# Value column sum moved from GpSimd into the first attention pass on VectorE, with the accumulator rehomed, the first pass's loop split around the partition sum, and the final denominator step reordered

A Trainium2 kernel in raw Bass, reviewed for correctness before it was run.

## The reference

~~~python
import numpy as np
import jax
import jax.numpy as jnp
def _softmax(x, axis=-1):
    return jax.nn.softmax(x, axis=axis)
def _gelu(x):
    return jax.nn.gelu(x, approximate=True)
def _silu(x):
    return jax.nn.silu(x)
def _sigmoid(x):
    return jax.nn.sigmoid(x)
def _layernorm(x, axis=-1, eps=1e-05):
    m = jnp.mean(x, axis=axis, keepdims=True)
    v = jnp.var(x, axis=axis, keepdims=True)
    return (x - m) / jnp.sqrt(v + eps)
def _scatter_add(tgt, idx, src, axis=0):
    return tgt.at[idx].add(src)
def _segment_sum(src, seg, n):
    return jax.ops.segment_sum(src, seg, n)
kernel_name = 'mk_adj_resnorm_d1_adj_r2_ecdd06'
def setup_inputs(seed: int=0):
    np.random.seed(seed)
    _w = jnp.asarray
    def _rec_inputs():
        import jax
        import jax.numpy as jnp
        _gk = jax.random.key(seed)
        x = 7.22e-05 + 1 * jax.random.normal(jax.random.fold_in(_gk, 1), (4096, 512), jnp.float32)
        _w = (1.0 + jnp.arange(4096, dtype=jnp.float32)) ** (-0.5)
        _w = _w / _w.mean()
        _pij = jnp.clip(0.000488281 * _w[:, None] * _w[None, :], 0.0, 1.0)
        _a = jax.random.uniform(jax.random.fold_in(_gk, 2), (4096, 4096)) < _pij
        _af = _a.astype(jnp.float32)
        adj = _af
        return (x, adj)
    x, adj = _rec_inputs()
    def _L0_gnn_setup():
        import jax, jax.numpy as jnp
        import numpy as np
        N = 4096
        D = 512
        key = jax.random.key(seed)
        ks = jax.random.split(key, 13)
        w_scale = 1.0 / np.sqrt(D)
        inp = {'query': jax.random.normal(ks[0], (N, D), dtype=jnp.float32), 'key': jax.random.normal(ks[1], (N, D), dtype=jnp.float32), 'value': jax.random.normal(ks[2], (N, D), dtype=jnp.float32), 'adj_matrix': jax.random.randint(ks[3], (N, N), 0, 2).astype(jnp.float32), 'Wq': jax.random.normal(ks[4], (D, D), dtype=jnp.float32) * w_scale, 'bq': jax.random.normal(ks[5], (D,), dtype=jnp.float32) * 0.01, 'Wk': jax.random.normal(ks[6], (D, D), dtype=jnp.float32) * w_scale, 'bk': jax.random.normal(ks[7], (D,), dtype=jnp.float32) * 0.01, 'Wv': jax.random.normal(ks[8], (D, D), dtype=jnp.float32) * w_scale, 'bv': jax.random.normal(ks[9], (D,), dtype=jnp.float32) * 0.01, 'Wm': jax.random.normal(ks[10], (D, D), dtype=jnp.float32) * w_scale, 'bm': jax.random.normal(ks[11], (D,), dtype=jnp.float32) * 0.01}
        return inp
    _L0_gnn_all = _L0_gnn_setup()
    _L0_gnn_in = {k: v for k, v in _L0_gnn_all.items() if k in ('key', 'value', 'Wq', 'bq', 'Wk', 'bk', 'Wv', 'bv', 'Wm', 'bm')}
    del _L0_gnn_all
    return {'x': x, 'adj': adj, 'L0_gnn_key': _L0_gnn_in['key'], 'L0_gnn_value': _L0_gnn_in['value'], 'L0_gnn_Wq': _L0_gnn_in['Wq'], 'L0_gnn_bq': _L0_gnn_in['bq'], 'L0_gnn_Wk': _L0_gnn_in['Wk'], 'L0_gnn_bk': _L0_gnn_in['bk'], 'L0_gnn_Wv': _L0_gnn_in['Wv'], 'L0_gnn_bv': _L0_gnn_in['bv'], 'L0_gnn_Wm': _L0_gnn_in['Wm'], 'L0_gnn_bm': _L0_gnn_in['bm']}
def reference(x, adj, L0_gnn_key, L0_gnn_value, L0_gnn_Wq, L0_gnn_bq, L0_gnn_Wk, L0_gnn_bk, L0_gnn_Wv, L0_gnn_bv, L0_gnn_Wm, L0_gnn_bm):
    import jax
    import jax.numpy as jnp
    def _L0_gnn_ref(query, key, value, adj_matrix, Wq, bq, Wk, bk, Wv, bv, Wm, bm):
        import jax, jax.numpy as jnp
        import numpy as np
        N = 4096
        D = 512
        q = query @ Wq.T + bq
        k = key @ Wk.T + bk
        v = value @ Wv.T + bv
        scale = q.shape[0] ** 0.5
        scores = jnp.einsum('nd,md->nm', q, k) / scale
        adj_scores = scores * adj_matrix
        adj_scores = jnp.where(jnp.abs(adj_scores) < 1e-05, -1000000000.0, adj_scores)
        prob = jax.nn.softmax(adj_scores, axis=-1)
        x = jnp.einsum('nm,md->nd', prob, v)
        return x @ Wm.T + bm
    x = _layernorm(x + _L0_gnn_ref(x, L0_gnn_key, L0_gnn_value, adj, L0_gnn_Wq, L0_gnn_bq, L0_gnn_Wk, L0_gnn_bk, L0_gnn_Wv, L0_gnn_bv, L0_gnn_Wm, L0_gnn_bm), axis=-1)
    return x
_drawn_inputs = setup_inputs
def setup_inputs(seed=0):
    import zlib
    import numpy as np
    out = dict(_drawn_inputs(seed))
    spreads = {}
    factors = {'L0_gnn_bq': 61.364, 'L0_gnn_bk': 64.0, 'L0_gnn_bv': 6.99, 'L0_gnn_bm': 6.509}
    for name, (base, spread) in spreads.items():
        noise = np.random.default_rng([zlib.crc32(name.encode()), seed]).standard_normal(out[name].shape)
        drawn = base * np.exp(spread * noise) if base else spread * noise
        out[name] = jnp.asarray(drawn.astype(out[name].dtype))
    for name, factor in factors.items():
        out[name] = (out[name] * factor).astype(out[name].dtype)
    return out
~~~

## The kernel before

This version passed the check below.

Parts that the change does not touch are left out, as marked.

~~~python
from contextlib import ExitStack, contextmanager
import concourse.bass as bass
from concourse import mybir
F32 = mybir.dt.float32
BF16 = mybir.dt.bfloat16
I32 = mybir.dt.int32
ALU = mybir.AluOpType
ACT = mybir.ActivationFunctionType
AX_X = mybir.AxisListType.X
P = 128
N = 4096
D = 512
DC = D // P
T = N // P
HT = T // 2
G8 = P // HT
GK = N // G8
CH = 3
SLOTS = CH * P
GS = SLOTS // G8
SPC = P // G8
MAXR = -(-GK // GS)
NB = N // 512
HALVES = 2 * T
KV = 3
INV_SCALE = 1.0 / float(N) ** 0.5
MASKED = -1e9
TINY = 1e-5
C_ID = 0
C_DESC = C_ID + P
C_GRP = C_DESC + GK
C_SEL = C_GRP + P
C_BK = C_SEL + HT
C_BA = C_BK + 1
C_THR = C_BA + T
C_NEG = C_THR + MAXR - 1
C_EPS = C_NEG + 1
C_B = C_EPS + 1
C_ALL = C_B + 3 * DC
@contextmanager
def strided(eng, start, stop, step):
    with eng.Fori(0, (stop - start) // step) as m:
        yield m * step + start
def build(nc, adj_tiles, adj_cols, kv_rows, value, x, xT, wq, wk, wv, wmT, bm, consts, out):
    with ExitStack() as ctx:
        def sb(name, shape, dt=F32):
            return ctx.enter_context(nc.sbuf_tensor(name, shape, dt))
        def sem(name):
            return ctx.enter_context(nc.semaphore(name))
        bank = [ctx.enter_context(nc.psum_tensor(f"bank{i}", [P, 512], F32)) for i in range(8)]
# ... lines 51 to 56 left out
        G = sb("G", [P, DC, D])
# ... lines 58 to 65 left out
        denom = sb("denom", [P, T])
        small = sb("small", [P, 64])
        rounds_i = sb("rounds_i", [1, 1], I32)
        O = sb("O", [P, T, D])
        o_flat = O[:, :, :].rearrange("p t d -> p (t d)")
        adj_buf = [o_flat[:, i * 2048:(i + 1) * 2048] for i in range(4)]
        joined = [o_flat[:, 8192 + i * 1024:8192 + (i + 1) * 1024].bitcast(BF16) for i in range(2)]
        xT_buf = [o_flat[:, 10240 + i * 2048:10240 + (i + 1) * 2048].rearrange("p (d n) -> p d n", d=DC)
                  for i in range(2)]
        v_buf = [o_flat[:, 14336 + i * 1024:14336 + (i + 1) * 1024] for i in range(2)]
        kv = sb("kv", [P, KV, CH, 2 * D])
        kv_flat = kv[:, :, :, :].rearrange("p b c d -> p (b c d)")
        w_left = kv_flat[:, 0:2048].rearrange("p (e d) -> p e d", e=DC)
        w_right = kv_flat[:, 2048:4096].rearrange("p (e d) -> p e d", e=DC)
        v_left = kv_flat[:, 5120:7168].rearrange("p (e d) -> p e d", e=DC)
        m_right = kv_flat[:, 7168:9216].rearrange("p (e d) -> p e d", e=DC)
        beta_row = kv_flat[0:1, 4096:4096 + D]
        bm_row = kv_flat[0:1, 4608:4608 + D]
        adj_g = sb("adj_g", [P, KV, CH, P])
        keyT = sb("keyT", [P, DC, SLOTS])
        keyT_flat = keyT[:, :, :].rearrange("p a s -> p (a s)")
        v_acc = keyT_flat[:, 0:2 * D]
        c_part = keyT_flat[:, 2 * D:3 * D]
        work = sb("work", [P, 2064])
        probT = work[:, 0:2 * SLOTS].rearrange("p (b s) -> p b s", b=2)
        score = work[:, 2 * SLOTS:3 * SLOTS]
        size = work[:, 3 * SLOTS:4 * SLOTS]
        q_tile = work[:, 4 * SLOTS:4 * SLOTS + D].rearrange("p (a r) -> p a r", a=DC)
        M = work[:, 0:DC * D].rearrange("p (a d) -> p a d", a=DC)
        u_col = work[:, 2048:2052]
        w_col = work[:, 2052:2056]
# ... lines 97 to 122 left out
        weights2_in = sem("weights2_in")
        bm_in = sem("bm_in")
        filled = sem("filled")
        prep_ps = sem("prep_ps")
        prep_sb = sem("prep_sb")
        adj_in = [sem(f"adj_in{i}") for i in range(4)]
        xT_in = [sem(f"xT_in{i}") for i in range(2)]
        v_in = [sem(f"v_in{i}") for i in range(2)]
        v_added = sem("v_added")
        joined_sb = sem("joined_sb")
        joined_used = sem("joined_used")
        q_ps = sem("q_ps")
        q_sb = sem("q_sb")
        c_part_sb = sem("c_part_sb")
        c_ps = sem("c_ps")
        c_sb = sem("c_sb")
        left_sb = sem("left_sb")
        lead_sb = sem("lead_sb")
        lead_ps = sem("lead_ps")
# ... lines 142 to 190 left out
        FILLS = 4
        TAKES = 4 * GS // 8
# ... lines 193 to 195 left out
        key_bank = (bank[4], bank[5], bank[7])
        def one(ap, i):
            return ap[bass.ds(i, 1)].rearrange("a p n -> p (a n)")
        def cols(ap, start, n):
            return ap[:, bass.ds(start, n)]
        def wait_apart(eng, s, value):
            eng.wait_ge(s, value)
            eng.sem_inc(passed, 1)
        def tile_steps(eng, step):
            step(0, 0, 0, True, False, False)
            step(1, 0, 1, True, True, False)
            with eng.Fori(0, (T - 2) // 6) as m:
                for j in range(6):
                    step(m * 6 + (2 + j), m * 2 + (2 + j) // KV, 2 + j, True, True, True)
            step(T, T // KV, T % 6, False, True, True)
            step(T + 1, (T + 1) // KV, (T + 1) % 6, False, False, True)
        @contextmanager
        def more_rounds(eng):
            eng.wait_ge(rounds_ready, 1)
            n = eng.value_load(rounds_i[0:1, 0:1], min_val=0, max_val=MAXR - 1)
            with eng.If(n > 0):
                with eng.Fori(0, n) as m:
                    yield m + 1
        IN_BUF = [len(range(b, T, KV)) for b in range(KV)]
        block = ctx.enter_context(nc.Block())
        @block.sync
        def _(sp):
            sp.dma_start(cst[:, :], consts).then_inc(cst_in, 16)
            sp.dma_start(w_left, wq.rearrange("(e p) d -> p e d", p=P)).then_inc(weights_in, 16)
            sp.dma_start(w_right, wk.rearrange("(e p) d -> p e d", p=P)).then_inc(weights_in, 16)
            sp.dma_start(bm_row, bm).then_inc(bm_in, 16)
            def load_values(b, i):
                sp.wait_ge(v_added, b + 1)
                sp.dma_start(v_buf[i], one(v_rows, b)).then_inc(v_in[i], 16)
            def load_xT(nb, j):
                sp.wait_ge(c_ps, nb + 1)
                sp.dma_start(xT_buf[j], xT[bass.ds(nb, 1)].rearrange("a p d n -> p (a d) n")
                             ).then_inc(xT_in[j], 16)
            def load_block(nb, j, first=False):
                for i in range(8):
                    sp.wait_ge(joined_sb, nb * 8 + (i + 1))
                    sp.dma_start(adj_buf[i % 4], one(adj_tiles, nb * 8 + i)).then_inc(adj_in[i % 4], 16)
                    if i == 1:
                        for k in range(2):
                            load_values(nb * 2 + k, k)
                    if i == 3:
                        load_xT(nb, j)
                    if i == 5 and first:
                        sp.dma_start(v_left, wv.rearrange("(e p) d -> p e d", p=P)).then_inc(weights2_in, 16)
                        sp.dma_start(m_right, wmT.rearrange("(e p) d -> p e d", p=P)).then_inc(weights2_in, 16)
            load_block(0, 0, first=True)
            with strided(sp, 1, NB - 1, 2) as nb:
                for j in range(2):
                    load_block(nb + j, (1 + j) % 2)
            load_block(NB - 1, (NB - 1) % 2)
            sp.wait_ge(end_sb, 1)
            for i in range(4):
                sp.dma_start(x_buf[i], x_tiles[i]).then_inc(x_in[i], 16)
            def store(t, s):
                sp.wait_ge(fin_sb, t + 1)
                sp.dma_start(one(out_tiles, t), fin_buf[s % 2]).then_inc(stored[s % 2], 16)
            with strided(sp, 0, T - 4, 4) as t:
                for j in range(4):
                    store(t + j, j)
                    sp.dma_start(x_buf[j], one(x_tiles, t + (j + 4))).then_inc(x_in[j], 16)
            for t in range(T - 4, T):
                store(t, t)
            for i in range(2):
                sp.wait_ge(stored[i], 16 * (T // 2) + 16)
        @block.gpsimd
        def _(pool):
            nc.gpsimd.memset(v_acc, 0.0).then_inc(v_added, 2)
            def add_values(start, stop):
                with strided(pool, start, stop, 2) as b:
                    for j in range(2):
                        pool.wait_ge(v_in[j], b * 8 + 16)
                        pool.wait_ge(v_added, b + (j + 2))
                        nc.gpsimd.tensor_tensor(v_acc, v_acc, v_buf[j], ALU.add).then_inc(v_added, 1)
            add_values(0, 6)
            pool.wait_ge(prep_ps, 2 * DC + 5)
            pool.wait_ge(prep_sb, 2 * DC + 5)
            nc.gpsimd.memset(kv_flat, 0.0).then_inc(kv_zeroed, 1)
            add_values(6, 2 * NB)
            pool.wait_ge(kv_zeroed, 1)
            def gather(r, t, b, wait):
                n = r * T + t
                if wait:
                    wait_apart(pool, adjT_ps, n - (KV - 1))
                nc.gpsimd.tensor_copy(index_now[:, b, :], index[:, bass.ds(t, 1), :].rearrange("p a c -> p (a c)")
                                      ).then_inc(index_copied, 1)
                wait_apart(pool, index_copied, n + 1)
                for c in range(CH):
                    pool.indirect_dma_start(
# ... lines 289 to 291 left out
                if wait:
                    wait_apart(pool, pv_ps, n - (KV - 1))
                for c in range(CH):
                    pool.indirect_dma_start(
# ... lines 296 to 299 left out
            def gather_round(r):
                wait_apart(pool, index_ready, r * (4 * CH) + 2 * CH)
                for t in range(KV + 2):
                    gather(r, t, t % KV, t >= KV)
# ... lines 304 to 306 left out
                for t in range(HT - 2, HT + 1):
                    if t == HT:
                        wait_apart(pool, index_ready, r * (4 * CH) + 4 * CH)
                    gather(r, t, t % KV, True)
                with strided(pool, HT + 1, T, KV) as t:
# ... lines 312 to 314 left out
            with more_rounds(pool) as r:
                gather_round(r)
            pool.wait_ge(end_sb, 1)
            with strided(pool, 0, T, 4) as t:
                for j in range(4):
                    pool.wait_ge(x_in[j], t * 4 + 16)
                    nc.gpsimd.tensor_tensor(x_buf[j], x_buf[j], beta[:, :], ALU.add).then_inc(xb_sb, 1)
        @block.tensor
        def _(pe):
# ... lines 324 to 328 left out
            def scan(nb, h, i):
                wait_apart(pe, joined_sb, nb * 8 + (i + 5))
                for gg in range(G8 // 2):
                    m = i * (G8 // 2) + gg
                    at = (127 - m + h * (NB // 2) * DC * G8) - nb * (DC * G8)
                    mm = nc.tensor.matmul(bank[h][:, :], cols(one_hot, at, P),
                                          joined[i % 2][:, gg * GK:(gg + 1) * GK],
                                          start=False, stop=False, skip_group_check=True)
                mm.then_inc(joined_used, 1)
            for h in range(2):
                nc.tensor.matmul(bank[h][:, 0:P], one_hot[:, P:2 * P], one_hot[:, P:2 * P], start=True, stop=False,
# ... lines 340 to 357 left out
            def project(nb, j, a):
# ... lines 359 to 361 left out
                for d in range(DC):
                    mm = nc.tensor.matmul(bank[2 + a % 2][:, :], M[:, d, a * P:(a + 1) * P],
                                          xT_buf[j][:, d, :], start=(d == 0), stop=(d == DC - 1))
                mm.then_inc(q_ps, 1)
            def project_c(nb, j):
                pe.wait_ge(c_part_sb, nb * DC + DC)
                pe.wait_ge(c_sb, nb + 1)
                for k in range(4):
                    mm = nc.tensor.matmul(bank[4 + j][:, k:k + 1], c_part[:, k * P:(k + 1) * P], ones[:, 0:1],
                                          start=True, stop=True)
                mm.then_inc(c_ps, 1)
            for a in range(DC):
                scan(1, 0, 2 * a)
# ... lines 375 to 378 left out
                for e in range(DC):
                    mm = nc.tensor.matmul(bank[4 + a][:, :], v_left[:, e, a * P:(a + 1) * P], m_right[:, e, :],
                                          start=(e == 0), stop=(e == DC - 1))
                mm.then_inc(prep_ps, 1)
                project(0, 0, a)
            pe.wait_ge(prep_sb, 2 * DC + 3)
            for e in range(DC):
                mm = nc.tensor.matmul(bank[6][0:1, :], bias[2][:, e:e + 1], m_right[:, e, :],
                                      start=(e == 0), stop=(e == DC - 1))
            mm.then_inc(prep_ps, 1)
            project_c(0, 0)
            pe.wait_ge(prep_sb, 2 * DC + 4)
            nc.tensor.matmul(bank[7][:, :], ones[0:1, :], beta_row, start=True, stop=True).then_inc(prep_ps, 1)
            def block_step(nb, j, h):
                for a in range(DC):
# ... lines 394 to 402 left out
            def spread_slots(r, h):
                for c in range(CH):
                    pe.wait_ge(spread_sb, r * (2 * CH) + (h * CH + c + 1))
                    nc.tensor.matmul(bank[6 + h][:, c * HT:(c + 1) * HT],
                                     spread[:, c, :, :].rearrange("p g s -> p (g s)"), tile_select,
                                     start=True, stop=True).then_inc(spread_ps, 1)
            pe.wait_ge(prep_sb, 2 * DC + 5)
            spread_slots(0, 0)
            for a in range(DC):
                project(NB - 1, 1, a)
            project_c(NB - 1, 1)
            pe.wait_ge(v_added, 2 + 2 * NB)
            pe.wait_ge(lead_sb, 5)
            for k in range(2):
                mm = nc.tensor.matmul(bank[0][:, :], ones[:, :], v_acc[:, k * D:(k + 1) * D],
                                      start=(k == 0), stop=(k == 1))
            mm.then_inc(lead_ps, 1)
            nc.tensor.matmul(bank[1][0:1, 0:P], small[:, 42:43], ident, start=True, stop=True).then_inc(lead_ps, 1)
            pe.wait_ge(q_sb, NB * DC + 2)
            pe.wait_ge(c_sb, NB + 2)
            spread_slots(0, 1)
            def attend(r):
                wait_apart(pe, index_ready, r * (4 * CH) + 4 * CH)
                def step(t, third, s, new, mid, old):
                    n, p = r * T + t, s % 2
                    def keys(c):
                        ps = key_bank[c]
                        for a in range(DC):
                            mm = nc.tensor.transpose(ps[:, a * P:(a + 1) * P], kv[:, s % KV, c, a * P:(a + 1) * P],
                                                     ident)
                        mm.then_inc(keyT_ps, 1)
                    def scores(c, stop):
                        pe.wait_ge(keyT_sb, n * (CH - 1) + (stop - 1))
# ... lines 436 to 439 left out
                    if old:
                        pe.wait_ge(probT_sb, n - 1)
                        if s >= 4:
                            pe.wait_ge(o_sb, n - 3)
                        for c in range(CH):
                            mm = nc.tensor.matmul(bank[2 + p][:, :], probT[:, p, c * P:(c + 1) * P],
                                                  kv[:, (s - 2) % KV, c, D:2 * D], start=(c == 0), stop=(c == CH - 1))
                        mm.then_inc(pv_ps, 1)
                    if new:
                        items = r * IN_BUF[s % KV] + (third + 1)
                        pe.wait_ge(gathered[s % KV], items * (16 * CH))
                        for c in range(CH):
                            keys(c)
                        pe.wait_ge(adj_gathered[s % KV], items * (16 * CH))
                        if s >= 1:
                            pe.wait_ge(adjT_sb, n)
                        for c in range(CH):
                            mm = nc.tensor.transpose(bank[0][:, c * P:(c + 1) * P], adj_g[:, s % KV, c, :], ident)
                        mm.then_inc(adjT_ps, 1)
                        pe.wait_ge(q_tile_sb, n + 1)
                        pe.wait_ge(keyT0_sb, n + 1)
# ... lines 461 to 463 left out
                    if mid:
                        pe.wait_ge(weight_sb, n)
                        if s >= 2:
                            pe.wait_ge(probT_sb, n - 1)
                        for c in range(CH):
                            mm = nc.tensor.transpose(bank[1][:, c * P:(c + 1) * P], score[:, c * P:(c + 1) * P], ident)
                        mm.then_inc(probT_ps, 1)
                    if new:
                        scores(CH - 1, CH).then_inc(score_ps, 1)
                tile_steps(pe, step)
            attend(0)
            with more_rounds(pe) as r:
                spread_slots(r, 0)
                spread_slots(r, 1)
                attend(r)
            def out_step(t, s, new, old):
                if new:
                    pe.wait_ge(on_sb, t + 1)
                    if s >= 2:
                        pe.wait_ge(onT_sb, t - 1)
                    for a in range(DC):
                        mm = nc.tensor.transpose(bank[4 + s % 2][:, a * P:(a + 1) * P],
                                                 on_buf[s % 2][:, a * P:(a + 1) * P], ident)
                    mm.then_inc(onT_ps, 1)
                if old:
                    pe.wait_ge(onT_sb, t)
                    if s >= 3:
                        pe.wait_ge(y_sb, t - 2)
                    for a in range(DC):
                        mm = nc.tensor.matmul(bank[6 + s % 2][:, :], onT_buf[(s - 1) % 2][:, a, :], G[:, a, :],
                                              start=(a == 0), stop=(a == DC - 1))
                    mm.then_inc(y_ps, 1)
            for t in range(4):
                out_step(t, t, True, t >= 1)
# ... lines 498 to 502 left out
        def _(act):
            act.sem_inc(q_sb, 2)
            act.sem_inc(c_sb, 2)
            act.wait_ge(prep_sb, DC + 3)
            with strided(act, 0, NB, 2) as nb:
                for j in range(2):
                    for a in range(DC):
                        act.wait_ge(q_ps, nb * DC + (DC * j + a + 1))
                        nc.scalar.activation(cols(qT[:, a, :], nb * 512 + 512 * j, 512), bank[2 + a % 2][:, :],
                                             ACT.Identity, bias=u_col[:, a:a + 1]).then_inc(q_sb, 1)
                    act.wait_ge(c_ps, nb + (j + 3))
                    nc.scalar.activation(cols(c_cols, nb * 4 + 4 * j, 4), bank[4 + j][:, 0:4],
                                         ACT.Identity, bias=kappa).then_inc(c_sb, 1)
            def attend(r, first):
                def step(t, third, s, new, mid, old):
                    n, p = r * T + t, s % 2
                    def copy_keys(c):
                        act.wait_ge(keyT_ps, n * CH + (c + 1))
                        nc.scalar.activation(keyT[:, :, c * P:(c + 1) * P],
                                             key_bank[c][:, :].rearrange("p (a k) -> p a k", a=DC),
                                             ACT.Copy).then_inc(keyT_sb, 1)
                    if mid:
                        act.wait_ge(prod_sb, n)
                        nc.scalar.activation(size, score, ACT.Abs).then_inc(abs_sb, 1)
                    if new:
                        if s >= 1:
                            act.wait_ge(score_ps, n)
                        nc.scalar.activation(q_tile, qT[:, :, bass.ds(t * P, P)], ACT.Copy).then_inc(q_tile_sb, 1)
                        copy_keys(1)
                    if mid:
                        q = 1 - p
                        act.wait_ge(new_max_sb, n)
                        if not first:
                            nc.scalar.activation(alpha[:, q:q + 1], cols(neg_max, t - 1, 1), ACT.Exp,
# ... lines 537 to 539 left out
                        nc.scalar.activation(score, score, ACT.Exp, bias=new_max[:, q:q + 1],
                                             accum_out=p_sum[:, q:q + 1]).then_inc(exp_sb, 1)
                    if new:
                        copy_keys(2)
                    if mid:
                        act.wait_ge(probT_ps, n)
                        if s >= 3:
                            act.wait_ge(pv_ps, n - 2)
                        nc.scalar.activation(probT[:, q, :], bank[1][:, 0:SLOTS], ACT.Copy).then_inc(probT_sb, 1)
                tile_steps(act, step)
            attend(0, True)
            with more_rounds(act) as r:
                attend(r, False)
            act.wait_ge(rest_sb, 1)
            nc.scalar.activation(p_all, neg_max[:, :], ACT.Exp, bias=cst[:, C_NEG:C_NEG + 1]).then_inc(end_exp, 1)
            def out_step(t, s, new, old):
                if new:
                    act.wait_ge(onT_ps, t + 1)
                    if s >= 2:
                        act.wait_ge(y_ps, t - 1)
                    nc.scalar.activation(onT_buf[s % 2].rearrange("p a r -> p (a r)"), bank[4 + s % 2][:, :], ACT.Copy
                                         ).then_inc(onT_sb, 1)
                if old:
                    act.wait_ge(mean_sb, t - 1)
                    nc.scalar.activation(std[:, s % 2:s % 2 + 1], mean_var[:, s % 2, 1:2], ACT.Sqrt,
                                         bias=cst[:, C_EPS:C_EPS + 1]).then_inc(std_sb, 1)
            for t in range(4):
                out_step(t, t, True, t >= 2)
            with strided(act, 4, T, 4) as t:
                for j in range(4):
                    out_step(t + j, 4 + j, True, True)
            out_step(T, 4, False, True)
            out_step(T + 1, 5, False, True)
        @block.vector
        def _(dve):
            dve.sem_inc(joined_sb, 4)
            dve.sem_inc(stored[0], 16)
            dve.sem_inc(stored[1], 16)
            nc.vector.memset(ones[:, :], 1.0).then_inc(filled, 1)
            nc.vector.memset(one_hot, 0.0).then_inc(filled, 1)
            dve.wait_ge(filled, 2)
            nc.vector.memset(one_hot[:, 127:128], 1.0).then_inc(filled, 1)
            dve.wait_ge(cst_in, 16)
            nc.vector.tensor_tensor(small[:, 0:DC], cst[:, C_B:C_B + DC], cst[:, C_B + DC:C_B + 2 * DC], ALU.mult
                                    ).then_inc(filled, 1)
            def join(k, i):
# ... lines 586 to 589 left out
            def project_c(nb, j):
                dve.wait_ge(xT_in[j], nb * 8 + (16 - 8 * j))
                dve.wait_ge(prep_sb, DC + 3)
                dve.wait_ge(c_ps, nb + 2)
                for d in range(DC):
                    if d == 0:
                        nc.vector.tensor_scalar(c_part, xT_buf[j][:, d, :], w_col[:, d:d + 1], None, ALU.mult
                                                ).then_inc(c_part_sb, 1)
                    else:
                        dve.wait_ge(c_part_sb, nb * DC + d)
                        nc.vector.scalar_tensor_tensor(c_part, xT_buf[j][:, d, :], w_col[:, d:d + 1], c_part,
                                                       ALU.mult, ALU.add).then_inc(c_part_sb, 1)
            def join_block(nb, j):
                for i in range(8):
# ... lines 604 to 607 left out
            for a in range(DC):
                join(a + 1, (a + 1) % 4)
                dve.wait_ge(prep_ps, a + 1)
                nc.vector.tensor_scalar(M[:, a, :], bank[4 + a][:, :], INV_SCALE, None, ALU.mult).then_inc(prep_sb, 1)
            for k in range(DC + 1, 2 * DC + 1):
                join(k, k % 4)
            dve.wait_ge(prep_ps, DC + 2)
            nc.vector.tensor_scalar(u_col, bank[2][:, 0:DC], INV_SCALE, None, ALU.mult).then_inc(prep_sb, 1)
            nc.vector.tensor_scalar(w_col, bank[2][:, DC:2 * DC], INV_SCALE, None, ALU.mult).then_inc(prep_sb, 1)
            dve.wait_ge(prep_ps, DC + 3)
            nc.vector.tensor_scalar(small[:, 8:8 + DC], bank[3][:, 0:DC], INV_SCALE, 0.0, ALU.mult, ALU.add,
# ... lines 619 to 629 left out
            dve.wait_ge(bm_in, 16)
            nc.vector.tensor_tensor(beta_row, bank[6][0:1, :], bm_row, ALU.add).then_inc(prep_sb, 1)
            dve.wait_ge(prep_ps, 2 * DC + 5)
            nc.vector.tensor_copy(beta[:, :], bank[7][:, :]).then_inc(prep_sb, 1)
            def number_joined(h):
                dve.wait_ge(joined_used, (h + 1) * (HALVES // 2) + 2)
                nc.vector.scalar_tensor_tensor(left[:, h, :], bank[h][:, :], 0.0, descending, ALU.is_gt, ALU.mult
                                               ).then_inc(lead_sb, 1)
                dve.wait_ge(lead_sb, 2 * h + 1)
                nc.vector.tensor_scalar(bank[h][:, :], left[:, h, :], 0.0, 0.0, ALU.is_gt, ALU.add,
                                        accum_out=small[:, 40 + h:41 + h]).then_inc(lead_sb, 1)
                dve.wait_ge(lead_sb, 2 * h + 2)
            def take(r, h):
                for i in range(0, GS, 8):
# ... lines 644 to 650 left out
                for c in range(CH):
                    nc.vector.tensor_tensor(spread[:, c, :, :], group_mask,
                                            slots[:, h, c * SPC:(c + 1) * SPC].unsqueeze(1)
                                            .broadcast_to([P, G8, SPC]), ALU.mult).then_inc(spread_sb, 1)
            def index_slots(r, h):
                dve.wait_ge(spread_ps, r * (2 * CH) + (h + 1) * CH)
                tiles = slice(h * HT, (h + 1) * HT)
                for c in range(CH):
                    v = bank[6 + h][:, c * HT:(c + 1) * HT]
                    nc.vector.tensor_scalar(index[:, tiles, c], v, -float(G8), cst[:, C_BK:C_BK + 1],
                                            ALU.mult, ALU.add).then_inc(index_ready, 1)
                    nc.vector.scalar_tensor_tensor(index[:, tiles, CH + c], v, -float(G8 * T),
                                                   cst[:, C_BA + h * HT:C_BA + (h + 1) * HT],
                                                   ALU.mult, ALU.add).then_inc(index_ready, 1)
            for nb in range(2, NB // 2):
                join_block(nb, nb % 2)
            number_joined(0)
            take(0, 0)
            with strided(dve, NB // 2, NB, 2) as nb:
                for j in range(2):
                    join_block(nb + j, j)
            index_slots(0, 0)
            project_c(NB - 1, 1)
            number_joined(1)
            nc.vector.tensor_tensor(small[:, 42:43], small[:, 40:41], small[:, 41:42], ALU.max).then_inc(lead_sb, 1)
            take(0, 1)
            dve.wait_ge(lead_ps, 1)
            nc.vector.tensor_copy(vsum[:, :], bank[0][:, :]).then_inc(lead_sb, 1)
            dve.wait_ge(lead_ps, 2)
            nc.vector.tensor_reduce(small[0:1, 43:44], bank[1][0:1, 0:P], AX_X, ALU.max).then_inc(lead_sb, 1)
            index_slots(0, 1)
            dve.wait_ge(lead_sb, 7)
            nc.vector.tensor_scalar(small[0:1, 44:44 + MAXR - 1], cst[0:1, C_THR:C_THR + MAXR - 1], small[0:1, 43:44],
                                    0.0, ALU.is_lt, ALU.add, accum_out=small[0:1, 60:61]).then_inc(lead_sb, 1)
            dve.wait_ge(lead_sb, 8)
            nc.vector.tensor_copy(rounds_i[:, :], small[0:1, 60:61]).then_inc(rounds_ready, 1)
            dve.wait_ge(c_sb, NB + 2)
            def attend(r, first):
                def step(t, third, s, new, mid, old):
                    n, p = r * T + t, s % 2
                    if mid:
                        q = 1 - p
                        dve.wait_ge(score_ps, n)
                        dve.wait_ge(adjT_sb, n)
                        nc.vector.scalar_tensor_tensor(score, bank[6][:, 0:SLOTS], cols(c_cols, t - 1, 1),
                                                       adjT[:, :], ALU.add, ALU.mult).then_inc(prod_sb, 1)
                        dve.wait_ge(abs_sb, n)
                        nc.vector.tensor_scalar(size, size, TINY, MASKED, ALU.is_lt, ALU.mult).then_inc(tiny_sb, 1)
                        dve.wait_ge(tiny_sb, n)
                        nc.vector.tensor_tensor(score, score, size, ALU.add).then_inc(masked, 1)
                        dve.wait_ge(masked, n)
                        nc.vector.tensor_reduce(chunk_max[:, q:q + 1], score, AX_X, ALU.max, negate=True
# ... lines 703 to 718 left out
                    if mid:
# ... lines 720 to 723 left out
                        nc.vector.scalar_tensor_tensor(l if first else l_add[:, q:q + 1], p_rest[:, q:q + 1],
                                                       -float(SLOTS), p_sum[:, q:q + 1], ALU.mult, ALU.add
                                                       ).then_inc(denom_sb if first else sum_sb, 1)
                        if not first:
                            dve.wait_ge(alpha_sb, n - T)
                            dve.wait_ge(sum_sb, n - T)
                            nc.vector.scalar_tensor_tensor(l, l, alpha[:, q:q + 1], l_add[:, q:q + 1],
                                                           ALU.mult, ALU.add).then_inc(denom_sb, 1)
                        nc.vector.tensor_copy(cols(neg_max, t - 1, 1), new_max[:, q:q + 1]).then_inc(state_sb, 1)
                    if old:
                        dve.wait_ge(pv_ps, n - 1)
                        acc = O[:, bass.ds(t - 2, 1), :].rearrange("p a d -> p (a d)")
                        if first:
                            nc.vector.tensor_copy(acc, bank[2 + p][:, :]).then_inc(o_sb, 1)
                        else:
                            nc.vector.scalar_tensor_tensor(acc, acc, alpha[:, p:p + 1], bank[2 + p][:, :],
                                                           ALU.mult, ALU.add).then_inc(o_sb, 1)
                tile_steps(dve, step)
                dve.wait_ge(o_sb, r * T + T)
                dve.wait_ge(denom_sb, r * T + T)
                dve.wait_ge(state_sb, r * T + T)
            attend(0, True)
            with more_rounds(dve) as r:
                for h in range(2):
                    take(r, h)
                    index_slots(r, h)
                attend(r, False)
            dve.sem_inc(rest_sb, 1)
            dve.sem_inc(end_sb, 1)
            dve.wait_ge(end_exp, 1)
            nc.vector.scalar_tensor_tensor(denom[:, :], p_all, float(N), denom[:, :], ALU.mult, ALU.add
                                           ).then_inc(end_l, 1)
            dve.wait_ge(end_l, 1)
            nc.vector.reciprocal(r_denom[:, :], denom[:, :]).then_inc(end_l, 1)
            dve.wait_ge(end_l, 2)
            def out_step(t, s, new, mid, old):
                if new:
                    if s >= 2:
                        dve.wait_ge(onT_ps, t - 1)
                    nc.vector.scalar_tensor_tensor(on_buf[s % 2], vsum[:, :], cols(p_all, t, 1),
                                                   O[:, bass.ds(t, 1), :].rearrange("p a d -> p (a d)"),
                                                   ALU.mult, ALU.add).then_inc(on_sb, 1)
                if mid:
                    b = s % 2
# ... lines 768 to 771 left out
                    nc.vector.scalar_tensor_tensor(y_buf[b], bank[6 + (s + 1) % 2][:, :], cols(r_denom, t - 2, 1),
                                                   x_buf[(s - 2) % 4], ALU.mult, ALU.add).then_inc(y_sb, 1)
                    dve.wait_ge(y_sb, t - 1)
                    nc.vector.bn_stats(stats[:, b, :], y_buf[b]).then_inc(stats_sb, 1)
                    wait_apart(dve, stats_sb, t - 1)
                    nc.vector.bn_aggr(mean_var[:, b, :], stats[:, b, :]).then_inc(mean_sb, 1)
                if old:
                    b = (s - 3) % 2
                    dve.wait_ge(std_sb, t - 2)
                    nc.vector.reciprocal(rstd[:, b:b + 1], std[:, b:b + 1]).then_inc(rstd_sb, 1)
                    dve.wait_ge(rstd_sb, t - 2)
                    dve.wait_ge(stored[b], (t - s) * 8 + (16 * ((s - 3) // 2) + 16))
                    nc.vector.tensor_scalar(fin_buf[b], y_buf[b], mean_var[:, b, 0:1], rstd[:, b:b + 1],
                                            ALU.subtract, ALU.mult).then_inc(fin_sb, 1)
            for t in range(4):
                out_step(t, t, True, t >= 2, t >= 3)
            with strided(dve, 4, T, 4) as t:
                for j in range(4):
                    out_step(t + j, 4 + j, True, True, True)
            for t in range(T, T + 3):
                out_step(t, t, False, t < T + 2, True)
def layout(adj, key, value, x, Wq, Wk, Wv, Wm, bq, bk, bv, bm):
    import numpy as np
    a = adj.reshape(P, T, GK, 2, G8 // 2)
    const = np.zeros((P, C_ALL), np.float32)
# ... lines 797 to 820 left out
def kernel(x, adj, L0_gnn_key, L0_gnn_value, L0_gnn_Wq, L0_gnn_bq, L0_gnn_Wk, L0_gnn_bk, L0_gnn_Wv, L0_gnn_bv,
# ... lines 822 to 829 left out
    args = {n: nc.dram_tensor(n, a.shape, mybir.dt.from_np(a.dtype), kind="ExternalInput").ap()
            for n, a in arrays.items()}
    out = nc.dram_tensor("out", (N, D), F32, kind="ExternalOutput").ap()
# ... lines 833 to 836 left out
~~~

## The change

The column sum of `value` used to be built on GpSimd while the adjacency was scanned, and TensorE waited for it before attention could start. This version loads the value blocks after the last adjacency block and adds one per tile on VectorE during tiles 2 to 17 of the first pass. The partition sum is one small matmul pair between tiles 19 and 20. The accumulator moves from `keyT` to a part of `O` that is not yet in use, and the first two output tiles are issued before the denominator reciprocal so that TensorE starts sooner.

~~~diff
--- before.py
+++ after.py
@@ -71,8 +71,9 @@
         adj_buf = [o_flat[:, i * 2048:(i + 1) * 2048] for i in range(4)]
         joined = [o_flat[:, 8192 + i * 1024:8192 + (i + 1) * 1024].bitcast(BF16) for i in range(2)]
         xT_buf = [o_flat[:, 10240 + i * 2048:10240 + (i + 1) * 2048].rearrange("p (d n) -> p d n", d=DC)
                   for i in range(2)]
+        v_acc = o_flat[:, 13312:13312 + 2 * D]
         v_buf = [o_flat[:, 14336 + i * 1024:14336 + (i + 1) * 1024] for i in range(2)]
         kv = sb("kv", [P, KV, CH, 2 * D])
         kv_flat = kv[:, :, :, :].rearrange("p b c d -> p (b c d)")
         w_left = kv_flat[:, 0:2048].rearrange("p (e d) -> p e d", e=DC)
@@ -83,9 +84,8 @@
         bm_row = kv_flat[0:1, 4608:4608 + D]
         adj_g = sb("adj_g", [P, KV, CH, P])
         keyT = sb("keyT", [P, DC, SLOTS])
         keyT_flat = keyT[:, :, :].rearrange("p a s -> p (a s)")
-        v_acc = keyT_flat[:, 0:2 * D]
         c_part = keyT_flat[:, 2 * D:3 * D]
         work = sb("work", [P, 2064])
         probT = work[:, 0:2 * SLOTS].rearrange("p (b s) -> p b s", b=2)
         score = work[:, 2 * SLOTS:3 * SLOTS]
@@ -128,8 +128,11 @@
         adj_in = [sem(f"adj_in{i}") for i in range(4)]
         xT_in = [sem(f"xT_in{i}") for i in range(2)]
         v_in = [sem(f"v_in{i}") for i in range(2)]
         v_added = sem("v_added")
+        v_zeroed = sem("v_zeroed")
+        vsum_ps = sem("vsum_ps")
+        vsum_sb = sem("vsum_sb")
         joined_sb = sem("joined_sb")
         joined_used = sem("joined_used")
         q_ps = sem("q_ps")
         q_sb = sem("q_sb")
@@ -208,8 +211,22 @@
                 for j in range(6):
                     step(m * 6 + (2 + j), m * 2 + (2 + j) // KV, 2 + j, True, True, True)
             step(T, T // KV, T % 6, False, True, True)
             step(T + 1, (T + 1) // KV, (T + 1) % 6, False, False, True)
+        def first_tile_steps(eng, step, between):
+            step(0, 0, 0, True, False, False)
+            step(1, 0, 1, True, True, False)
+            with eng.Fori(0, 2) as m:
+                for j in range(6):
+                    step(m * 6 + (2 + j), m * 2 + (2 + j) // KV, 2 + j, True, True, True)
+            for t in range(14, 20):
+                step(t, t // KV, t, True, True, True)
+            between()
+            with eng.Fori(0, (T - 20) // 6) as m:
+                for j in range(6):
+                    step(m * 6 + (20 + j), m * 2 + (20 + j) // KV, 20 + j, True, True, True)
+            step(T, T // KV, T % 6, False, True, True)
+            step(T + 1, (T + 1) // KV, (T + 1) % 6, False, False, True)
         @contextmanager
         def more_rounds(eng):
             eng.wait_ge(rounds_ready, 1)
             n = eng.value_load(rounds_i[0:1, 0:1], min_val=0, max_val=MAXR - 1)
@@ -223,22 +240,16 @@
             sp.dma_start(cst[:, :], consts).then_inc(cst_in, 16)
             sp.dma_start(w_left, wq.rearrange("(e p) d -> p e d", p=P)).then_inc(weights_in, 16)
             sp.dma_start(w_right, wk.rearrange("(e p) d -> p e d", p=P)).then_inc(weights_in, 16)
             sp.dma_start(bm_row, bm).then_inc(bm_in, 16)
-            def load_values(b, i):
-                sp.wait_ge(v_added, b + 1)
-                sp.dma_start(v_buf[i], one(v_rows, b)).then_inc(v_in[i], 16)
             def load_xT(nb, j):
                 sp.wait_ge(c_ps, nb + 1)
                 sp.dma_start(xT_buf[j], xT[bass.ds(nb, 1)].rearrange("a p d n -> p (a d) n")
                              ).then_inc(xT_in[j], 16)
             def load_block(nb, j, first=False):
                 for i in range(8):
                     sp.wait_ge(joined_sb, nb * 8 + (i + 1))
                     sp.dma_start(adj_buf[i % 4], one(adj_tiles, nb * 8 + i)).then_inc(adj_in[i % 4], 16)
-                    if i == 1:
-                        for k in range(2):
-                            load_values(nb * 2 + k, k)
                     if i == 3:
                         load_xT(nb, j)
                     if i == 5 and first:
                         sp.dma_start(v_left, wv.rearrange("(e p) d -> p e d", p=P)).then_inc(weights2_in, 16)
@@ -247,8 +258,12 @@
             with strided(sp, 1, NB - 1, 2) as nb:
                 for j in range(2):
                     load_block(nb + j, (1 + j) % 2)
             load_block(NB - 1, (NB - 1) % 2)
+            with strided(sp, 0, 2 * NB, 2) as b:
+                for i in range(2):
+                    sp.wait_ge(v_added, b + (i + 1))
+                    sp.dma_start(v_buf[i], one(v_rows, b + i)).then_inc(v_in[i], 16)
             sp.wait_ge(end_sb, 1)
             for i in range(4):
                 sp.dma_start(x_buf[i], x_tiles[i]).then_inc(x_in[i], 16)
             def store(t, s):
@@ -263,20 +278,11 @@
             for i in range(2):
                 sp.wait_ge(stored[i], 16 * (T // 2) + 16)
         @block.gpsimd
         def _(pool):
-            nc.gpsimd.memset(v_acc, 0.0).then_inc(v_added, 2)
-            def add_values(start, stop):
-                with strided(pool, start, stop, 2) as b:
-                    for j in range(2):
-                        pool.wait_ge(v_in[j], b * 8 + 16)
-                        pool.wait_ge(v_added, b + (j + 2))
-                        nc.gpsimd.tensor_tensor(v_acc, v_acc, v_buf[j], ALU.add).then_inc(v_added, 1)
-            add_values(0, 6)
             pool.wait_ge(prep_ps, 2 * DC + 5)
             pool.wait_ge(prep_sb, 2 * DC + 5)
             nc.gpsimd.memset(kv_flat, 0.0).then_inc(kv_zeroed, 1)
-            add_values(6, 2 * NB)
             pool.wait_ge(kv_zeroed, 1)
             def gather(r, t, b, wait):
                 n = r * T + t
                 if wait:
@@ -410,14 +416,9 @@
             spread_slots(0, 0)
             for a in range(DC):
                 project(NB - 1, 1, a)
             project_c(NB - 1, 1)
-            pe.wait_ge(v_added, 2 + 2 * NB)
             pe.wait_ge(lead_sb, 5)
-            for k in range(2):
-                mm = nc.tensor.matmul(bank[0][:, :], ones[:, :], v_acc[:, k * D:(k + 1) * D],
-                                      start=(k == 0), stop=(k == 1))
-            mm.then_inc(lead_ps, 1)
             nc.tensor.matmul(bank[1][0:1, 0:P], small[:, 42:43], ident, start=True, stop=True).then_inc(lead_ps, 1)
             pe.wait_ge(q_sb, NB * DC + 2)
             pe.wait_ge(c_sb, NB + 2)
             spread_slots(0, 1)
@@ -469,14 +470,22 @@
                             mm = nc.tensor.transpose(bank[1][:, c * P:(c + 1) * P], score[:, c * P:(c + 1) * P], ident)
                         mm.then_inc(probT_ps, 1)
                     if new:
                         scores(CH - 1, CH).then_inc(score_ps, 1)
-                tile_steps(pe, step)
-            attend(0)
+                return step
+            def sum_values():
+                pe.wait_ge(v_added, 2 + 2 * NB)
+                pe.wait_ge(o_sb, 17)
+                for k in range(2):
+                    mm = nc.tensor.matmul(bank[2][:, :], ones[:, :], v_acc[:, k * D:(k + 1) * D],
+                                          start=(k == 0), stop=(k == 1))
+                mm.then_inc(vsum_ps, 1)
+                pe.wait_ge(vsum_sb, 1)
+            first_tile_steps(pe, attend(0), sum_values)
             with more_rounds(pe) as r:
                 spread_slots(r, 0)
                 spread_slots(r, 1)
-                attend(r)
+                tile_steps(pe, attend(r))
             def out_step(t, s, new, old):
                 if new:
                     pe.wait_ge(on_sb, t + 1)
                     if s >= 2:
@@ -545,12 +554,12 @@
                         act.wait_ge(probT_ps, n)
                         if s >= 3:
                             act.wait_ge(pv_ps, n - 2)
                         nc.scalar.activation(probT[:, q, :], bank[1][:, 0:SLOTS], ACT.Copy).then_inc(probT_sb, 1)
-                tile_steps(act, step)
-            attend(0, True)
+                return step
+            first_tile_steps(act, attend(0, True), lambda: None)
             with more_rounds(act) as r:
-                attend(r, False)
+                tile_steps(act, attend(r, False))
             act.wait_ge(rest_sb, 1)
             nc.scalar.activation(p_all, neg_max[:, :], ACT.Exp, bias=cst[:, C_NEG:C_NEG + 1]).then_inc(end_exp, 1)
             def out_step(t, s, new, old):
                 if new:
@@ -572,8 +581,9 @@
             out_step(T + 1, 5, False, True)
         @block.vector
         def _(dve):
             dve.sem_inc(joined_sb, 4)
+            dve.sem_inc(v_added, 2)
             dve.sem_inc(stored[0], 16)
             dve.sem_inc(stored[1], 16)
             nc.vector.memset(ones[:, :], 1.0).then_inc(filled, 1)
             nc.vector.memset(one_hot, 0.0).then_inc(filled, 1)
@@ -674,18 +684,19 @@
             number_joined(1)
             nc.vector.tensor_tensor(small[:, 42:43], small[:, 40:41], small[:, 41:42], ALU.max).then_inc(lead_sb, 1)
             take(0, 1)
             dve.wait_ge(lead_ps, 1)
-            nc.vector.tensor_copy(vsum[:, :], bank[0][:, :]).then_inc(lead_sb, 1)
-            dve.wait_ge(lead_ps, 2)
             nc.vector.tensor_reduce(small[0:1, 43:44], bank[1][0:1, 0:P], AX_X, ALU.max).then_inc(lead_sb, 1)
             index_slots(0, 1)
-            dve.wait_ge(lead_sb, 7)
+            dve.wait_ge(lead_sb, 6)
             nc.vector.tensor_scalar(small[0:1, 44:44 + MAXR - 1], cst[0:1, C_THR:C_THR + MAXR - 1], small[0:1, 43:44],
                                     0.0, ALU.is_lt, ALU.add, accum_out=small[0:1, 60:61]).then_inc(lead_sb, 1)
-            dve.wait_ge(lead_sb, 8)
+            dve.wait_ge(lead_sb, 7)
             nc.vector.tensor_copy(rounds_i[:, :], small[0:1, 60:61]).then_inc(rounds_ready, 1)
             dve.wait_ge(c_sb, NB + 2)
+            dve.wait_ge(c_ps, NB + 2)
+            nc.vector.memset(v_acc, 0.0).then_inc(v_zeroed, 1)
+            dve.wait_ge(v_zeroed, 1)
             def attend(r, first):
                 def step(t, third, s, new, mid, old):
                     n, p = r * T + t, s % 2
                     if mid:
@@ -737,26 +748,31 @@
                             nc.vector.tensor_copy(acc, bank[2 + p][:, :]).then_inc(o_sb, 1)
                         else:
                             nc.vector.scalar_tensor_tensor(acc, acc, alpha[:, p:p + 1], bank[2 + p][:, :],
                                                            ALU.mult, ALU.add).then_inc(o_sb, 1)
-                tile_steps(dve, step)
+                    if first and new and 2 <= s < 2 + 2 * NB:
+                        dve.wait_ge(v_in[p], t * 8 - 8 * p)
+                        dve.wait_ge(v_added, t)
+                        nc.vector.tensor_tensor(v_acc, v_acc, v_buf[p], ALU.add).then_inc(v_added, 1)
+                return step
+            def copy_sum():
+                dve.wait_ge(vsum_ps, 1)
+                nc.vector.tensor_copy(vsum[:, :], bank[2][:, :]).then_inc(vsum_sb, 1)
+            def settle(r):
                 dve.wait_ge(o_sb, r * T + T)
                 dve.wait_ge(denom_sb, r * T + T)
                 dve.wait_ge(state_sb, r * T + T)
-            attend(0, True)
+            first_tile_steps(dve, attend(0, True), copy_sum)
+            settle(0)
             with more_rounds(dve) as r:
                 for h in range(2):
                     take(r, h)
                     index_slots(r, h)
-                attend(r, False)
+                tile_steps(dve, attend(r, False))
+                settle(r)
             dve.sem_inc(rest_sb, 1)
             dve.sem_inc(end_sb, 1)
             dve.wait_ge(end_exp, 1)
-            nc.vector.scalar_tensor_tensor(denom[:, :], p_all, float(N), denom[:, :], ALU.mult, ALU.add
-                                           ).then_inc(end_l, 1)
-            dve.wait_ge(end_l, 1)
-            nc.vector.reciprocal(r_denom[:, :], denom[:, :]).then_inc(end_l, 1)
-            dve.wait_ge(end_l, 2)
             def out_step(t, s, new, mid, old):
                 if new:
                     if s >= 2:
                         dve.wait_ge(onT_ps, t - 1)
@@ -782,10 +798,17 @@
                     dve.wait_ge(rstd_sb, t - 2)
                     dve.wait_ge(stored[b], (t - s) * 8 + (16 * ((s - 3) // 2) + 16))
                     nc.vector.tensor_scalar(fin_buf[b], y_buf[b], mean_var[:, b, 0:1], rstd[:, b:b + 1],
                                             ALU.subtract, ALU.mult).then_inc(fin_sb, 1)
-            for t in range(4):
-                out_step(t, t, True, t >= 2, t >= 3)
+            for t in range(2):
+                out_step(t, t, True, False, False)
+            nc.vector.scalar_tensor_tensor(denom[:, :], p_all, float(N), denom[:, :], ALU.mult, ALU.add
+                                           ).then_inc(end_l, 1)
+            dve.wait_ge(end_l, 1)
+            nc.vector.reciprocal(r_denom[:, :], denom[:, :]).then_inc(end_l, 1)
+            dve.wait_ge(end_l, 2)
+            for t in range(2, 4):
+                out_step(t, t, True, True, t >= 3)
             with strided(dve, 4, T, 4) as t:
                 for j in range(4):
                     out_step(t + j, 4 + j, True, True, True)
             for t in range(T, T + 3):
~~~

## The check

The check is the build for the chip, then a run in the instruction-level simulator with its race detector on. The run must end, and the outputs must be finite and agree with the reference within bounds. The ways it can end:

A. it passes
B. a data race: two accesses to the same memory (SBUF, PSUM or DRAM) that nothing orders, a PSUM bank conflict among them
C. a semaphore race: a wait that different increments can meet, or an increment or clear that is not ordered with a wait and can change what the wait sees
D. deadlock or hang: instructions wait on each other for ever, whether the build finds the cycle, the simulator stops, or the run times out
E. NaN or inf turns up in an output or on the way
F. wrong values: finite, but they differ from the reference by more than the check allows
G. a read of memory that was never written or still holds another tile's data, or an access out of bounds
H. the build refuses the kernel: no space, an operand or instruction that the hardware rules do not allow, or a check of the builder such as low-precision accumulation
I. the chip stops the program with an error

## The review, before the run

**Home of `v_acc`.** `o_flat[:, 13312:14336]` is the upper half of `xT_buf[1]` (12288–14336) and is also O tiles 26 and 27.
- The last readers of `xT_buf[1]` are `project(NB - 1, 1, a)` on PE and DVE's own `project_c(NB - 1, 1)`.
- DVE clears it after `dve.wait_ge(c_ps, NB + 2)`. The visible waits imply `c_ps` starts at 2, so 10 means the eighth `project_c` has finished. PE runs it after the projections and after waiting for `c_part_sb`.
- The first add follows `dve.wait_ge(v_zeroed, 1)`.
- O tile 26 is written at step 28. PE reads `v_acc` between steps 19 and 20, and DVE waits for `vsum_ps` in `copy_sum`. Safe.

**`v_buf`.** It covers O tiles 28–31, first written at step 30. The last add is at t=17 and waits for its load. Safe.

**Counts for `v_added` and `v_in`.**
- `dve.sem_inc(v_added, 2)` gives 2. SP waits for `b + (i + 1)`: 1 and 2 pass at once, and 3 needs the add at t=2, which is the last reader of `v_buf[0]`.
- The adds run for s in 2..17. `Fori(0, 2)` uses s=2..7 twice (12 adds), and the unrolled steps have s=14..17 (4 adds). The later loop has s=20..25 (none). That makes 16 adds and a total of 18, which matches `2 + 2 * NB`.
- `t * 8 - 8 * p` gives 16 at t=2, 16 at t=3, 32 at t=4, 128 at t=16 and 128 at t=17. Each semaphore gets eight loads of 16. A second load on one semaphore is issued only after the add that waited for the first, so no increment can stand in for another.
- `dve.wait_ge(v_added, t)` orders each add behind the previous one.

**Split loop.** Tiles are 2–13, 14–19 and 20–31.
- `third` stays t // 3: t=14 gives 4, and t=20 gives 6, rising by 2 per trip.
- s keeps its residue mod 6, so parity and `s % KV` agree with the old code.
- Guards such as `s >= 4` now hold in more steps, but those waits already ran with the same form at other tiles.

**Bank 2, the place deserving the least trust.**
- Step 18 writes tile 16 into bank 2. DVE's copy brings `o_sb` to 17, and `pe.wait_ge(o_sb, 17)` waits for exactly that.
- Step 19 uses bank 3. PE then holds at `vsum_sb` until DVE has read bank 2, so step 20 cannot overwrite it.
- DVE reaches `copy_sum` after its step 19, whose visible waits on PE (`score_ps` 19, `pv_ps` 18) are met by PE steps up to 19. No cycle appears, and SP's loads depend only on DVE adds.
- ACT does not touch bank 2 in attention.

**`vsum` on one engine.** DVE has no direct wait on `vsum_sb` before `out_step`. The order still exists: copy, `vsum_sb`, PE, then a later `pv_ps` that DVE awaits. The Trainium skill's VectorE page says same-engine order alone does not make a read after write safe; here the trip through PE supplies it.

**`lead_sb` and `lead_ps`.** Two `number_joined` calls give 4, the max gives 5, the reduce 6 and the threshold 7. The waits are 5, 6 and 7. `lead_ps` has one increment and one wait of 1. Bank 0's last DVE access is covered by PE's wait for 5.

**Pool.** The clear of `kv_flat` keeps both prep waits at 13, which follow every weight and bias reader. Gathers still wait for `index_ready`. Dropping the adds removes no needed order that the shown code reveals.

**`keyT`.** Only `c_part` remains there. PE's key transposes follow `project_c`, so the copies into `keyT` stay ordered.

**Output head.** `out_step(0)` and `out_step(1)` with only `new` do not use `r_denom`. They follow `end_exp`. The first `mid` is at t=2, after `dve.wait_ge(end_l, 2)`.

**Numerics and build.** The values, the fp32 sums and the ones matmul are the same. Three semaphores and a few register expressions are added. The remaining doubt lies in unseen lines that might alias or wait on something changed here.

Chances: A 87%, B 4%, C 2%, D 3%, E 0.5%, F 1%, G 1%, H 1%, I 0.5%.

Forecast: A

## The result

The version passed the check.

## Which parts matter

Each of these was run through the same check:

- the change without its part at lines 251 to 419 (from `sp.wait_ge(end_sb, 1)`) of the kernel before: failed with a data race ("RaceCondition: Single-core race (core 0) / WRITE(O) without proper synchronization with prior op WRITE(O) which is Pool instruction #5, but this WRITE is only synchronized with Pool instructions through #4. The current op is SDMA packets on HWDGE queue of SP (qSPDynamicHW) engines 0,1,2,3,4,5,6,7,8,9,10,11,12,13,14,15 (#19 on engine 0). / Prior Instruction I-337 :  PL Memset out=[dt.float32@O_set+13312:[[16384, 128], [1, 1024]]] mode=Const constant=0  update:S[v_added]+=2")
- the change without its part at lines 745 to 787 (from `attend(0, True)`) of the kernel before: deadlocked ("DeadlockException: Deadlock detected! / simulate(): machine quiescent with 18 timeline(s) still parked — deadlock: /   core 0 I-2469: parked on SemWait { wait: SyncWait { sync_type: semaphore, id: 147, ant_name: Some("keyT0_sb"), wait_mode: sem_ge_imm, wait_value: Some(1), wait_reg: None }, receive_overhead_ns: 12 }")

## Why

The version passes. Two runs with a part left out bear on it; the rest is counting in the code shown.

**Home of `v_acc`.** `o_flat[:, 13312:13312 + 2 * D]` lies inside `xT_buf[1]` (12288–14336) and is also O tiles 26 and 27. The accumulator may therefore be cleared only after the last x block has been used.
- The clear now sits on VectorE, behind `dve.wait_ge(c_ps, NB + 2)`.
- In the first left-out run, GpSimd kept its early `memset` while `v_acc` already had its new address. The detector reported unordered writes to `O`: a "Pool instruction #5" Memset at offset 13312 against an SP-queue DMA. The message does not give the DMA's range. Among the SP destinations shown in `O`, only `xT_buf[1]` covers that offset. Moving the address without moving the clear is thus a fault.
- The older `dve.wait_ge(c_sb, NB + 2)` reaches the same point through ScalarE, which waits for `c_ps` first. Whether the direct wait is also needed was not run.
- At the other end, tile 26 is written at step 28, long after `copy_sum` has waited for the partition sum.

**Driving the steps.** `attend` now returns `step`, so each engine must pass it to a stepping function.
- In the second left-out run, VectorE's bare `attend(0, True)` builds a function and issues nothing.
- PE's step 0 contains `pe.wait_ge(keyT0_sb, n + 1)`, which is 1. The reported parked wait has that name and value.
- The increment of `keyT0_sb` is in lines left out. With no VectorE step issued, the likely holder is work that was never emitted, not a cycle.

**`v_buf` reuse.** `v_added` starts at 2, and add number k (from 0) makes it 3 + k. Load b waits for b + 1, which is add b − 2, the last reader of that buffer. A target one lower would let the load overwrite values still being added (not run). The add at tile t waits for `t * 8 - 8 * p`: 16, 16, 32, up to 128 and 128.

**Sixteen adds.** The guard `2 <= s < 2 + 2 * NB` takes s = 2..7 on two trips and s = 14..17 once each, and rejects 20..25. The total is 18, as PE awaits. Numbering the later loop from s = 2 would have emitted more adds, waiting for `v_in` counts (160 and up) that the sixteen loads do not reach (not run).

**Bank 2.** Step 18 makes the 17th `o_sb`, which is VectorE's read of bank 2. PE waits for it and only then writes the sum. In code order both PE's sum and VectorE's `copy_sum` stand after step 19 and before step 20. PE then holds at `pe.wait_ge(vsum_sb, 1)`, so step 20 cannot overwrite bank 2 before the copy.

**`vsum` on one engine.** VectorE writes and later reads `vsum` without a wait on `vsum_sb`. The order goes through PE: `vsum_sb`, step 20's `pv_ps`, then VectorE's wait for it.

**Renumbering.** `lead_sb` now runs 5, 6, 7, and `lead_ps` has one increment. An old target of 8, or of 2 for `lead_ps`, could not be met.

No run isolates the last five places. The late denominator step was not tested separately either: the second left-out run stopped in attention.

## On a chip

A simulator pass does not show what the move does to speed. The Trainium skill's SBUF page says a VectorE instruction with two SBUF inputs contends with GpSimd instructions that read SBUF, and the new adds run while GpSimd is copying indices and issuing gathers. Nothing shown measures that on a chip.

## The review in hindsight

The forecast was right. Its first check was the one a run later confirmed as critical. It noted that `v_acc` "is also O tiles 26 and 27" and lies in the upper half of `xT_buf[1]`, and it then tied VectorE's clear to the end of the eighth `project_c`. The first left-out run fails at that overlap once the clear goes back to GpSimd's start.

Its work on bank 2 was also concrete. It matched the 17th `o_sb` to step 18 and placed PE's sum and VectorE's copy between the same two steps. For `vsum` it did not rely on VectorE's own program order but traced the trip through PE, which is what orders the read.

It marked the starting value of `c_ps` as implied by the visible waits and named unseen lines as the remaining doubt. It did not say that every engine's call site must now drive the returned `step`, which the second left-out run shows to be essential on VectorE. The change does this on all three engines, so nothing was missed in the result.

## What to carry to other kernels

When a buffer moves to a new address, list everything that overlaps the new range, and check that its first write waits for the last earlier use of that range and that the next use waits for its last read. A clear that was harmless at the old address became a race at the new one in the first left-out run. When a function that emitted instructions is turned into one that returns a step, check that every engine's call site runs the step: one engine left out deadlocked the kernel.
